# Sync queue of the convolution-attention-norm kernel: when the frames of x are loaded, relative to the strip carries and output stores

A Trainium2 kernel in raw Bass, reviewed for correctness before it was run.

## The reference

~~~python
import numpy as np
import jax
import jax.numpy as jnp
def _softmax(x, axis=-1):
    return jax.nn.softmax(x, axis=axis)
def _gelu(x):
    return jax.nn.gelu(x, approximate=True)
def _silu(x):
    return jax.nn.silu(x)
def _sigmoid(x):
    return jax.nn.sigmoid(x)
def _layernorm(x, axis=-1, eps=1e-5):
    m = jnp.mean(x, axis=axis, keepdims=True)
    v = jnp.var(x, axis=axis, keepdims=True)
    return (x - m) / jnp.sqrt(v + eps)
def _scatter_add(tgt, idx, src, axis=0):
    return tgt.at[idx].add(src)
def _segment_sum(src, seg, n):
    return jax.ops.segment_sum(src, seg, n)
kernel_name = 'mk_conv_seq_d1_conv_nchw256_4bc06a'
def setup_inputs(seed: int = 0):
    np.random.seed(seed)
    _w = jnp.asarray
    def _rec_inputs():
        import jax
        import jax.numpy as jnp
        _gk = jax.random.key(seed)
        x = 7.22e-05 + 1 * jax.random.normal(jax.random.fold_in(_gk, 1), (32, 256, 32, 32), jnp.float32)
        return x
    x = _rec_inputs()
    def _L0_conv_setup():
        import jax, jax.numpy as jnp
        import numpy as np
        T_FRAME = 8
        BN_EPS = 1e-05
        def _conv1x1(x_flat, w, b):
            return jnp.einsum('oc,ncp->nop', w, x_flat) + b[None, :, None]
        key = jax.random.key(seed)
        ks = jax.random.split(key, 9)
        N, C, H, W = (32, 256, 32, 32)
        scale = 1.0 / np.sqrt(C)
        return {'x': jax.random.normal(ks[0], (N, C, H, W), dtype=jnp.float32), 'w1': jax.random.normal(ks[1], (C, C), dtype=jnp.float32) * scale, 'b1': jax.random.normal(ks[2], (C,), dtype=jnp.float32) * 0.01, 'w2': jax.random.normal(ks[3], (C, C), dtype=jnp.float32) * scale, 'b2': jax.random.normal(ks[4], (C,), dtype=jnp.float32) * 0.01, 'w0': jax.random.normal(ks[5], (C, C), dtype=jnp.float32) * scale, 'b0': jax.random.normal(ks[6], (C,), dtype=jnp.float32) * 0.01, 'gamma': jax.random.normal(ks[7], (C,), dtype=jnp.float32) * 0.1 + 1.0, 'beta': jax.random.normal(ks[8], (C,), dtype=jnp.float32) * 0.01}
    _L0_conv_all = _L0_conv_setup()
    _L0_conv_in = {k: v for k, v in _L0_conv_all.items() if k in ('w1', 'b1', 'w2', 'b2', 'w0', 'b0', 'gamma', 'beta', )}
    del _L0_conv_all
    return {
        "x": x,
        "L0_conv_w1": _L0_conv_in["w1"],
        "L0_conv_b1": _L0_conv_in["b1"],
        "L0_conv_w2": _L0_conv_in["w2"],
        "L0_conv_b2": _L0_conv_in["b2"],
        "L0_conv_w0": _L0_conv_in["w0"],
        "L0_conv_b0": _L0_conv_in["b0"],
        "L0_conv_gamma": _L0_conv_in["gamma"],
        "L0_conv_beta": _L0_conv_in["beta"],
    }
def reference(x, L0_conv_w1, L0_conv_b1, L0_conv_w2, L0_conv_b2, L0_conv_w0, L0_conv_b0, L0_conv_gamma, L0_conv_beta):
    import jax
    import jax.numpy as jnp
    def _L0_conv_ref(x, w1, b1, w2, b2, w0, b0, gamma, beta):
        import jax, jax.numpy as jnp
        import numpy as np
        T_FRAME = 8
        BN_EPS = 1e-05
        def _conv1x1(x_flat, w, b):
            return jnp.einsum('oc,ncp->nop', w, x_flat) + b[None, :, None]
        N, C, H, W = x.shape
        T = T_FRAME
        V = N // T
        xv = x.reshape(V, T, C, H, W)
        x1 = jnp.concatenate([xv[:, :1], xv[:, :-1]], axis=1)
        x2 = jnp.concatenate([x1[:, :1], x1[:, :-1]], axis=1)
        HW = H * W
        xf = x.reshape(N, C, HW)
        x1f = x1.reshape(N, C, HW)
        x2f = x2.reshape(N, C, HW)
        phi1 = _conv1x1(x1f, w1, b1)
        phi2 = _conv1x1(x2f, w2, b2)
        phi0 = _conv1x1(xf, w0, b0)
        scores = jnp.einsum('nca,ncb->nab', phi1, phi2) * C ** (-0.5)
        attn = jax.nn.softmax(scores, axis=2)
        out = jnp.einsum('ntg,ncg->nct', attn, phi0)
        out = out.reshape(N, C, H, W)
        mean = jnp.mean(out, axis=(0, 2, 3), keepdims=True)
        var = jnp.var(out, axis=(0, 2, 3), keepdims=True)
        out = (out - mean) * jax.lax.rsqrt(var + BN_EPS)
        out = out * gamma[None, :, None, None] + beta[None, :, None, None]
        return x + out
    def _gn(v, G=32, eps=1e-5):
        B_, C_, H_, W_ = v.shape
        g = v.reshape(B_, G, C_ // G, H_, W_)
        m = jnp.mean(g, axis=(2, 3, 4), keepdims=True)
        s = jnp.var(g, axis=(2, 3, 4), keepdims=True)
        return ((g - m) / jnp.sqrt(s + eps)).reshape(v.shape)
    def _ln_c(v, eps=1e-6):
        m = jnp.mean(v, axis=1, keepdims=True)
        s = jnp.var(v, axis=1, keepdims=True)
        return (v - m) / jnp.sqrt(s + eps)
    def _ln_t(v, eps=1e-5):
        m = jnp.mean(v, axis=-1, keepdims=True)
        s = jnp.var(v, axis=-1, keepdims=True)
        return (v - m) / jnp.sqrt(s + eps)
    def _to_tokens(v):
        B_, C_, H_, W_ = v.shape
        return v.reshape(B_, C_, H_ * W_).transpose(0, 2, 1)
    def _from_tokens(t, like):
        B_, C_, H_, W_ = like.shape
        return t.transpose(0, 2, 1).reshape(B_, C_, H_, W_)
    x = _L0_conv_ref(x, L0_conv_w1, L0_conv_b1, L0_conv_w2, L0_conv_b2, L0_conv_w0, L0_conv_b0, L0_conv_gamma, L0_conv_beta)
    return x
_drawn_inputs = setup_inputs
def setup_inputs(seed=0):
    import zlib
    import numpy as np
    out = dict(_drawn_inputs(seed))
    spreads = {}
    factors = {'L0_conv_b1': 8.0, 'L0_conv_b2': 8.0, 'L0_conv_b0': 8.0, 'L0_conv_beta': 8.0}
    for name, (base, spread) in spreads.items():
        noise = np.random.default_rng([zlib.crc32(name.encode()), seed]).standard_normal(out[name].shape)
        drawn = base * np.exp(spread * noise) if base else spread * noise
        out[name] = jnp.asarray(drawn.astype(out[name].dtype))
    for name, factor in factors.items():
        out[name] = (out[name] * factor).astype(out[name].dtype)
    return out
~~~

## The kernel before

This version passed the check below.

~~~python
from contextlib import ExitStack
import numpy as np
import concourse.bass as bass
from concourse import mybir
from concourse.alu_op_type import AluOpType as ALU
ACT = mybir.ActivationFunctionType
F32 = mybir.dt.float32
F32R = mybir.dt.float32r
AX_X = mybir.AxisListType.X
P = 128
T = 8
SBUF_START = 16640
EPS = 1e-5
STEPS = T - 1
STRIPS = 8
SLOTS = STEPS * STRIPS
BLOCK = 32
CARRY = 4
LAG = 8
HEAD = 12
XRING = 3
STAGES = 2
N_STRIP = SLOTS
N_PAIR = SLOTS // 4
N_Z = 2 * STEPS
N_VAL = 4 * T
N_SPLIT = 2 * T
N_OUT = 4 * T
CARRIED = 16 * 16
def nth(v, per_video, index):
    return v * per_video + (index + 1)
def values_frame(k, last=False):
    step, strip = divmod(k, STRIPS)
    if k == SLOTS - 1:
        return None if last else T
    return step + 1 if strip == (STRIPS - 1 if step < 2 else 4) else None
def nth_by_two(v, per_video, index):
    assert per_video % 2 == 0 and index % 2 == 1
    return (v * (per_video // 2) + (index + 1) // 2) * 2
def units_of_slot(k):
    units = [("scores", k)]
    step, strip = divmod(k, STRIPS)
    if strip == STRIPS - 1:
        units += [("z", 2 * (step + 1) + m) for m in range(2)]
    frame = values_frame(k)
    if frame is not None:
        units += [("values", 4 * frame + j) for j in range(4)]
    return units
BUFFERS = 3
UNITS = [u for k in range(SLOTS) for u in units_of_slot(k)]
assert len(UNITS) % BUFFERS == 0
BUFFER = {u: n % BUFFERS for n, u in enumerate(UNITS)}
def before_in_buffer(unit):
    n = UNITS.index(unit) - BUFFERS
    kind, index = UNITS[n]
    return (kind, index) if n >= 0 else (kind, index - {"scores": N_STRIP, "z": N_Z, "values": N_VAL}[kind])
def out_quarter(k):
    step, eighth = divmod(k - LAG, STRIPS)
    return step, eighth // 4, eighth % 4 // 2, eighth % 2 == 1
def out_tiles(k):
    step, half, m, _ = out_quarter(k)
    if step == 0:
        return [(f, 4 * half + 2 * m + f) for f in range(2)]
    if step > 0:
        return [(step + 1, 4 * (step + 1) + 2 * half + m)]
    frame = step + 1 + STEPS
    return [(frame, 4 * frame + 2 * half + m - N_OUT)]
def conv_attention_norm(nc, x, w1, b1, w2, b2, w0, b0, gamma, beta, out):
    N, C, H, W = x.shape
    HW = H * W
    VIDEOS = N // T
    assert C == 2 * P and HW == STRIPS * P and N % T == 0
    SCALE = float(C) ** -0.5
    CW = C + 2
    HALF = HW // 2
    x_d = x.rearrange("n (c p) h w -> n p c (h w)", p=P)
    out_d = out.rearrange("n (c p) h w -> n p c (h w)", p=P)
    attended_d = nc.dram_tensor("attended", (N, P, 2, HW), F32, kind="Internal").ap()
    with ExitStack() as ctx:
        def sem(name):
            return ctx.enter_context(nc.semaphore(name))
        places = {}
        top = [SBUF_START]
        def sb(name, shape, dt, at=None):
            size = int(np.prod(shape[1:])) * 4
            places[name] = top[0] if at is None else at
            if at is None:
                top[0] += -(-size // 32) * 32
            return nc.alloc_sbuf_tensor_at(name, shape, dt, offset=places[name])
        def psum(name, shape):
            return ctx.enter_context(nc.psum_tensor(name, shape, F32))
        stats = sb("stats", [P, 2, 2 * N, 6], F32)
        gamma_c = sb("gamma_c", [P, 2], F32)
        beta_c = sb("beta_c", [P, 2], F32)
        weights_loaded = sem("weights_loaded")
        ident_zero = sem("ident_zero")
        ident_ready = sem("ident_ready")
        prep_mm = sem("prep_mm")
        prep_hi = sem("prep_hi")
        prep_ready = sem("prep_ready")
        x_loaded = sem("x_loaded")
        x_hi = sem("x_hi")
        x_split = sem("x_split")
        scores_done = sem("scores_done")
        max_done = sem("max_done")
        shift_done = sem("shift_done")
        exp_done = sem("exp_done")
        recip_done = sem("recip_done")
        probs_done = sem("probs_done")
        flipped = sem("flipped")
        carried = [sem(f"carried{i}") for i in range(2)]
        turned_hi = sem("turned_hi")
        turned_split = sem("turned_split")
        z_done = sem("z_done")
        z_hi = sem("z_hi")
        z_split = sem("z_split")
        values_done = sem("values_done")
        values_hi = sem("values_hi")
        values_split = sem("values_split")
        out_done = sem("out_done")
        out_copied = sem("out_copied")
        stats_done = sem("stats_done")
        out_stored = [sem(f"out_stored{i}") for i in range(STAGES)]
        xs = sb("xs", [P, XRING, 2, 2, HW], F32R)
        zs = sb("zs", [P, 2, 2, HW], F32R)
        vs = sb("vs", [P, 2, 2, STRIPS, C], F32R)
        ps = sb("ps", [P, 2, 2, HALF // BLOCK, STRIPS, BLOCK], F32R)
        Q = sb("Q", [P, 2, P // BLOCK, 2, STRIPS, BLOCK], F32)
        turned = sb("turned", [P, 2 * P // BLOCK, STRIPS, BLOCK], F32)
        probs = sb("probs", [P, HW], F32)
        stage = sb("stage", [P, STAGES, HALF], F32)
        mh = sb("mh", [P, 2, C], F32R)
        ml = sb("ml", [P, 2, C], F32R)
        wvh = sb("wvh", [P, 2, CW], F32R)
        wvl = sb("wvl", [P, 2, CW], F32R)
        r_bias = sb("r_bias", [P, 1], F32)
        b0_c = sb("b0_c", [P, 2], F32)
        u_c = sb("u_c", [P, 2], F32)
        b1_c = sb("b1_c", [P, 2], F32)
        b2_c = sb("b2_c", [P, 2], F32)
        ident = sb("ident", [P, P], F32)
        r_all = sb("r_all", [P, T, STRIPS], F32)
        negmax = sb("negmax", [P, 2], F32)
        shift = sb("shift", [P, 2], F32)
        total = sb("total", [P, 2], F32)
        inverse = sb("inverse", [P, 2], F32)
        xh, xl = xs[:, :, 0], xs[:, :, 1]
        zh, zl = zs[:, 0], zs[:, 1]
        vh, vl = vs[:, :, 0], vs[:, :, 1]
        ph, pl = ps[:, :, 0], ps[:, :, 1]
        sp = [psum(f"sp{i}", [P, 2, HALF]) for i in range(BUFFERS)]
        op = [psum(f"op{i}", [P, HALF]) for i in range(2)]
        FRAME = 2 * HW * 4
        homes = [("xs", 0), ("xs", 2), ("vs", 0), ("xs", 4), ("zs", 0), ("Q", 0), ("ps", 0), ("ps", 2)]
        RING = len(homes)
        ROUNDS = N // RING
        assert N % RING == 0
        pairs = [sb(f"pair{i}", [P, 2, 2, HW], F32, at=places[name] + k * FRAME) for i, (name, k) in enumerate(homes)]
        moments = sb("moments", [P, 2, 2], F32)
        varied = sb("varied", [P, 2], F32)
        root = sb("root", [P, 2], F32)
        guess = sb("guess", [P, 2], F32)
        error = sb("error", [P, 2], F32)
        gain = sb("gain", [P, 2], F32)
        offset = sb("offset", [P, 2], F32)
        chain = sem("chain")
        var_ready = sem("var_ready")
        root_ready = sem("root_ready")
        affine_ready = sem("affine_ready")
        pair_loaded = [sem(f"pair_loaded{i}") for i in range(RING)]
        pair_scaled = sem("pair_scaled")
        pair_summed = sem("pair_summed")
        pair_stored = [sem(f"pair_stored{i}") for i in range(RING)]
        w1_s, w2_s, w0_s = [sb(name, [P, 2, C], F32, at=places["Q"] + n * 2 * C * 4)
                            for n, name in enumerate(("w1_s", "w2_s", "w0_s"))]
        def strip_of(parts, k):
            blocks = parts.shape[1]
            first = k % 2 + (8 * (k // 2 % 2) if blocks == HALF // BLOCK else 0)
            return parts[:, first:first - k % 2 + 8:2].rearrange("p i j s -> p i (j s)")
        def arrival(k):
            return turned[:] if k // 2 % 2 == 0 else strips_landing[:, (k // 4) % 2]
        landing = sb("landing", [P, XRING, 2, 2, HW], F32, at=places["xs"])[:, :, 1]
        strips_landing = sb("strips_landing", list(ps.shape), F32, at=places["ps"])[:, :, 1]
        def span(a, b):
            return slice(a * P, b * P)
        with nc.Block() as block:
            @block.gpsimd
            def _(pool):
                nc.gpsimd.memset(ident[:], 0.0).then_inc(ident_zero, 1)
                pool.wait_ge(ident_zero, 1)
                nc.gpsimd.affine_select(out=ident[:], in_=ident[:], compare_op=ALU.not_equal, fill=1.0,
                                        base=0, pattern=[[-1, P]], channel_multiplier=1).then_inc(ident_ready, 1)
                def turned_lo_of(v, k):
                    half = (k // 4) % 2
                    pool.wait_ge(turned_hi, nth(v, N_STRIP, k))
                    nc.gpsimd.tensor_tensor(strip_of(pl[:, half], k), strip_of(arrival(k), k),
                                            strip_of(ph[:, half].bitcast(F32), k), ALU.subtract
                                            ).then_inc(turned_split, 1)
                for k in range(CARRY, HEAD):
                    turned_lo_of(0, k - CARRY)
                with pool.Fori(0, VIDEOS - 1) as v:
                    for k in range(HEAD, SLOTS):
                        turned_lo_of(v, k - CARRY)
                    for k in range(HEAD):
                        turned_lo_of(v + 1, k - CARRY)
                for k in range(HEAD, SLOTS + CARRY):
                    turned_lo_of(VIDEOS - 1, k - CARRY)
            @block.sync
            def _(sp_):
                for dst, src in ((w1_s, w1), (w2_s, w2), (w0_s, w0)):
                    sp_.dma_start(dst[:], src.rearrange("(t p) c -> p t c", p=P)).then_inc(weights_loaded, 16)
                with nc.allow_non_contiguous_dma(reason="five columns of 256 numbers"):
                    for dst, src in ((b1_c, b1), (b2_c, b2), (b0_c, b0), (gamma_c, gamma), (beta_c, beta)):
                        sp_.dma_start(dst[:], src.rearrange("(t p) -> p t", p=P)).then_inc(weights_loaded, 16)
                def load_x(v, frame):
                    sp_.dma_start(landing[:, frame % T % XRING], x_d[v * T + frame]).then_inc(x_loaded, 16)
                def carry(v, k):
                    sp_.wait_ge(flipped, nth(v, N_STRIP, k))
                    if k // 2 % 2 == 0 and not (isinstance(v, int) and nth(v, N_STRIP, k - 4) <= 0):
                        sp_.wait_ge(turned_split, nth_by_two(v, N_STRIP, k - 4))
                    to = arrival(k)
                    base = to.shape[1] - 2 * P // BLOCK if k // 2 % 2 else 0
                    for i in range(P // BLOCK):
                        for j in range(P // BLOCK):
                            sp_.dma_start(
                                to[BLOCK * j:BLOCK * (j + 1), base + 2 * i:base + 2 * i + 2],
                                Q[BLOCK * i:BLOCK * (i + 1), k // 2 % 2, j]).then_inc(carried[k // 2 % 2], 16)
                def load_pair(n, i):
                    sp_.dma_start(pairs[i][:, 0], attended_d[n]).then_inc(pair_loaded[i], 16)
                    sp_.dma_start(pairs[i][:, 1], x_d[n]).then_inc(pair_loaded[i], 16)
                def slot(v, k, first=False, last=False, tail=False):
                    step, strip = divmod(k, STRIPS)
                    if not tail:
                        if strip == 0:
                            sp_.wait_ge(z_done, nth(v, N_Z, 2 * step + 1))
                            load_x(v, step + 1)
                        if k % 4 == 1:
                            carry(v, k)
                    _, half, m, second = out_quarter(k)
                    if second and not (first and k < LAG):
                        for frame, tile in out_tiles(k):
                            n = v * T + (frame if tile >= 0 else frame - T)
                            sp_.wait_ge(out_copied, nth(v, N_OUT, tile))
                            sp_.dma_start(attended_d[n][:, m, half * HALF:(half + 1) * HALF],
                                          stage[:, tile % STAGES, :]).then_inc(out_stored[tile % STAGES], 16)
                    if k % 4 == 3 and not tail:
                        carry(v, k)
                    if k == SLOTS - 5 and not last and not tail:
                        sp_.wait_ge(x_hi, nth(v, N_SPLIT, 2 * 7))
                        load_x(v, T)
                for k in range(HEAD):
                    slot(0, k, first=True)
                with sp_.Fori(0, VIDEOS - 1) as v:
                    for k in range(HEAD, SLOTS):
                        slot(v, k)
                    for k in range(HEAD):
                        slot(v + 1, k)
                end = VIDEOS - 1
                left = {
                    STRIPS * 6: [(0, [(z_done, nth(end, N_Z, 2 * 6 + 1))])],
                    SLOTS - 3: [(1, [(values_done, nth(end, N_VAL, 4 * 7 + 3))])],
                    SLOTS: [(2, [(out_done, nth(end, N_OUT, 4 * 6 + 3))]),
                            (3, [(scores_done, VIDEOS * N_STRIP)]), (4, [])],
                    SLOTS + 3: [(5, [(c, VIDEOS * N_PAIR * CARRIED) for c in carried])],
                    SLOTS + 4: [(6, [(out_done, nth(end, N_OUT, 4 * 7 + 1))]), (7, [])],
                }
                for k in range(HEAD, SLOTS + LAG):
                    if k < SLOTS:
                        slot(end, k, last=True)
                    else:
                        slot(VIDEOS, k - SLOTS, tail=True)
                    if k == STRIPS * 6:
                        for s in out_stored:
                            sp_.wait_ge(s, 16 * end * N_OUT // STAGES)
                    for i, waits in left.get(k, []):
                        for done, count in waits:
                            sp_.wait_ge(done, count)
                        load_pair(i, i)
                for s in out_stored:
                    sp_.wait_ge(s, 16 * VIDEOS * N_OUT // STAGES)
                with sp_.Fori(1, ROUNDS) as g:
                    for i in range(RING):
                        sp_.wait_ge(pair_stored[i], 16 * g)
                        load_pair(g * RING + i, i)
            @block.tensor
            def _(pe):
                def product(outs, weights, movings, start=True, stop=True):
                    n = len(weights)
                    for c, (w_hi, w_lo) in enumerate(weights):
                        for w, part in ((w_hi, 0), (w_hi, 1), (w_lo, 0)):
                            for h, o in enumerate(outs):
                                mm = nc.tensor.matmul(o, w, movings[c][h][part],
                                                      start=start and c == 0 and part == 0 and w is w_hi,
                                                      stop=stop and c == n - 1 and w is w_lo)
                    return mm
                pe.wait_ge(weights_loaded, 16 * 8)
                pe.wait_ge(ident_ready, 1)
                for i in range(2):
                    for o in range(2):
                        nc.tensor.matmul(sp[0][:, i, 0:C], w1_s[:, o, span(i, i + 1)], w2_s[:, o, :],
                                         start=o == 0, stop=o == 1)
                for i in range(2):
                    for o in range(2):
                        nc.tensor.transpose(sp[1][:, i, span(o, o + 1)], w0_s[:, o, span(i, i + 1)], ident[:])
                for at, (w, b) in enumerate(((w2_s, b1_c), (w1_s, b2_c))):
                    for m in range(2):
                        for o in range(2):
                            nc.tensor.matmul(op[0][:, 2 * at + m:2 * at + m + 1], w[:, o, span(m, m + 1)],
                                             b[:, o:o + 1], start=o == 0, stop=o == 1)
                for o in range(2):
                    mm = nc.tensor.matmul(op[0][:, 4:5], b1_c[:, o:o + 1].to_broadcast([P, P]),
                                          b2_c[:, o:o + 1], start=o == 0, stop=o == 1)
                mm.then_inc(prep_mm, 1)
                def wait_buffer(v, unit):
                    kind, index = before_in_buffer(unit)
                    if kind == "scores":
                        if not (isinstance(v, int) and nth(v, N_STRIP, index) <= 0):
                            pe.wait_ge(exp_done, nth(v, N_STRIP, index))
                    elif kind == "z":
                        pe.wait_ge(z_split, nth(v, N_Z, index))
                    else:
                        pe.wait_ge(values_split, nth(v, N_VAL, index))
                def scores(v, k):
                    step, strip = divmod(k, STRIPS)
                    key = max(step - 1, 0) % XRING
                    wait_buffer(v, ("scores", k))
                    if strip == 0:
                        pe.wait_ge(z_split, nth(v, N_Z, 2 * step + 1))
                    a = span(strip, strip + 1)
                    halves = [slice(h * HALF, (h + 1) * HALF) for h in range(2)]
                    product([sp[BUFFER["scores", k]][:, h, :] for h in range(2)],
                            [(zh[:, c, a], zl[:, c, a]) for c in range(2)],
                            [[(xh[:, key, c, s], xl[:, key, c, s]) for s in halves] for c in range(2)]
                            ).then_inc(scores_done, 1)
                def make_z(v, frame):
                    for m in range(2):
                        index = 2 * frame + m
                        q = frame % STEPS % XRING
                        wait_buffer(v, ("z", index))
                        pe.wait_ge(x_split, nth(v, N_SPLIT, 2 * (frame if frame < STEPS else T) + 1))
                        halves = [slice(h * HALF, (h + 1) * HALF) for h in range(2)]
                        product([sp[BUFFER["z", index]][:, h, :] for h in range(2)],
                                [(mh[:, c, span(m, m + 1)], ml[:, c, span(m, m + 1)]) for c in range(2)],
                                [[(xh[:, q, c, s], xl[:, q, c, s]) for s in halves] for c in range(2)]
                                ).then_inc(z_done, 1)
                def make_values(v, frame):
                    q = frame % T % XRING
                    for j in range(4):
                        index = 4 * frame + j
                        wait_buffer(v, ("values", index))
                        pe.wait_ge(x_split, nth(v, N_SPLIT, 2 * frame + 1))
                        for i in range(2):
                            a = span(2 * j + i, 2 * j + i + 1)
                            mm = product([sp[BUFFER["values", index]][:, i, 0:CW]],
                                         [(xh[:, q, c, a], xl[:, q, c, a]) for c in range(2)],
                                         [[(wvh[:, c, :], wvl[:, c, :])] for c in range(2)])
                        mm.then_inc(values_done, 1)
                def attend(v, k):
                    step, half, m, second = out_quarter(k)
                    for frame, tile in out_tiles(k):
                        if not second:
                            if m == 0:
                                pe.wait_ge(turned_split, nth(v, N_STRIP, STRIPS * step + 4 * half + 3))
                                pe.wait_ge(values_split, nth(v, N_VAL, 4 * (step + 1) + 3 if step >= 0 else -1))
                            if not (isinstance(v, int) and nth(v, N_OUT, tile - 2) <= 0):
                                pe.wait_ge(out_copied, nth(v, N_OUT, tile - 2))
                        gs = range(4 * second, 4 * second + 4)
                        mm = product([op[tile % 2][:].rearrange("p (n s) -> p n s", s=BLOCK)],
                                     [(vh[:, frame % 2, g, span(m, m + 1)], vl[:, frame % 2, g, span(m, m + 1)])
                                      for g in gs],
                                     [[(ph[:, half, :, g, :], pl[:, half, :, g, :])] for g in gs],
                                     start=not second, stop=second)
                        if second:
                            mm.then_inc(out_done, 1)
                def slot(v, k, first=False, last=False):
                    step, strip = divmod(k, STRIPS)
                    scores(v, k)
                    if strip == STRIPS - 1 and not (last and step == STEPS - 1):
                        make_z(v, step + 1)
                    if not (first and k < LAG):
                        attend(v, k)
                    frame = values_frame(k, last)
                    if frame is not None:
                        make_values(v, frame)
                pe.wait_ge(prep_ready, 1)
                make_z(-1, STEPS)
                make_values(-1, T)
                for k in range(HEAD):
                    slot(0, k, first=True)
                with pe.Fori(0, VIDEOS - 1) as v:
                    for k in range(HEAD, SLOTS):
                        slot(v, k)
                    for k in range(HEAD):
                        slot(v + 1, k)
                for k in range(HEAD, SLOTS):
                    slot(VIDEOS - 1, k, last=True)
                for k in range(LAG):
                    attend(VIDEOS, k)
            @block.scalar
            def _(act):
                act.dma_start(landing[:, 0], x_d[0]).then_inc(x_loaded, 16)
                act.wait_ge(prep_mm, 1)
                nc.scalar.activation(mh[:], sp[0][:, :, 0:C], ACT.Copy, scale=SCALE).then_inc(prep_hi, 1)
                nc.scalar.activation(wvh[:, :, 0:C], sp[1][:, :, 0:C], ACT.Copy).then_inc(prep_hi, 1)
                def split_x(v, frame, c):
                    q = frame % T % XRING
                    act.wait_ge(x_loaded, 16 * nth(v, T, frame))
                    nc.scalar.activation(xh[:, q, c, :], landing[:, q, c, :], ACT.Copy).then_inc(x_hi, 1)
                def values_hi_of(v, frame):
                    for j in range(4):
                        act.wait_ge(values_done, nth(v, N_VAL, 4 * frame + j))
                        nc.scalar.activation(vh[:, frame % 2, 2 * j:2 * j + 2, :],
                                             sp[BUFFER["values", 4 * frame + j]][:, :, 0:C],
                                             ACT.Copy).then_inc(values_hi, 1)
                def z_hi_of(v, index):
                    for m in range(2):
                        act.wait_ge(z_done, nth(v, N_Z, index + m))
                        nc.scalar.activation(zh[:, m, :], sp[BUFFER["z", index + m]][:].rearrange("p a b -> p (a b)"),
                                             ACT.Identity, bias=u_c[:, m:m + 1]).then_inc(z_hi, 1)
                def turned_hi_of(v, k):
                    act.wait_ge(carried[k // 2 % 2], CARRIED * nth(v, N_PAIR, k // 4))
                    if k % 4 == 0 and not (isinstance(v, int) and v == 0 and k + CARRY - 1 < LAG):
                        act.wait_ge(out_done, nth(v, N_OUT, out_tiles(k + CARRY - 1)[-1][1]))
                    nc.scalar.activation(strip_of(ph[:, (k // 4) % 2], k), strip_of(arrival(k), k), ACT.Copy
                                         ).then_inc(turned_hi, 1)
                def copy_out(v, k):
                    _, _, m, second = out_quarter(k)
                    if second:
                        for _, tile in out_tiles(k):
                            act.wait_ge(out_done, nth(v, N_OUT, tile))
                            if not (isinstance(v, int) and nth(v, N_OUT, tile - STAGES) <= 0):
                                act.wait_ge(out_stored[tile % STAGES],
                                            16 * (v * (N_OUT // STAGES) + (tile - tile % STAGES) // STAGES))
                                act.wait_ge(stats_done, nth(v, N_OUT, tile - STAGES))
                            for r in range(2):
                                copy = nc.scalar.activation(
                                    stage[:, tile % STAGES, span(2 * r, 2 * r + 2)].rearrange(
                                        "p (k i s) -> p i k s", k=2, s=BLOCK),
                                    op[tile % 2][:, span(2 * r, 2 * r + 2)].rearrange(
                                        "p (i k s) -> p i k s", k=2, s=BLOCK),
                                    ACT.Identity, bias=b0_c[:, m:m + 1])
                            copy.then_inc(out_copied, 1)
                def slot(v, k, first=False, last=False):
                    step, strip = divmod(k, STRIPS)
                    act.wait_ge(shift_done, nth(v, N_STRIP, k))
                    if not (first and k < 1):
                        act.wait_ge(flipped, nth(v, N_STRIP, k - 1))
                    nc.scalar.activation(probs[:], sp[BUFFER["scores", k]][:].rearrange("p a b -> p (a b)"),
                                         ACT.Exp, bias=shift[:, k % 2:k % 2 + 1],
                                         accum_out=total[:, k % 2:k % 2 + 1]).then_inc(exp_done, 1)
                    if strip == STRIPS - 1 and not (last and step == STEPS - 1):
                        z_hi_of(v, 2 * (step + 1))
                    if not (first and k < CARRY):
                        turned_hi_of(v, k - CARRY)
                    if not (first and k < LAG):
                        copy_out(v, k)
                    frame = values_frame(k, last)
                    if frame is not None:
                        values_hi_of(v, frame)
                    if strip in (1, 2):
                        split_x(v, step + 1, strip - 1)
                    if k in (SLOTS - 3, SLOTS - 2) and not last:
                        split_x(v, T, k - (SLOTS - 3))
                for c in range(2):
                    split_x(0, 0, c)
                z_hi_of(-1, 2 * STEPS)
                values_hi_of(-1, T)
                for k in range(HEAD):
                    slot(0, k, first=True)
                with act.Fori(0, VIDEOS - 1) as v:
                    for k in range(HEAD, SLOTS):
                        slot(v, k)
                    for k in range(HEAD):
                        slot(v + 1, k)
                for k in range(HEAD, SLOTS):
                    slot(VIDEOS - 1, k, last=True)
                for k in range(LAG):
                    if k < CARRY:
                        turned_hi_of(VIDEOS, k - CARRY)
                    copy_out(VIDEOS, k)
                act.wait_ge(var_ready, 1)
                nc.scalar.activation(root[:], varied[:], ACT.Sqrt).then_inc(root_ready, 1)
                act.wait_ge(affine_ready, 1)
                def scale(n, i, g):
                    act.wait_ge(pair_loaded[i], 32 * (g + 1))
                    for c in range(2):
                        nc.scalar.activation(pairs[i][:, 0, c, :], pairs[i][:, 0, c, :], ACT.Identity,
                                             bias=offset[:, c:c + 1], scale=gain[:, c:c + 1]).then_inc(pair_scaled, 1)
                def store(n, i):
                    act.wait_ge(pair_summed, 2 * (n + 1))
                    act.dma_start(out_d[n], pairs[i][:, 0]).then_inc(pair_stored[i], 16)
                scale(0, 0, 0)
                for i in range(1, RING):
                    scale(i, i, 0)
                    store(i - 1, i - 1)
                with act.Fori(1, ROUNDS) as g:
                    for i in range(RING):
                        store(g * RING + i - 1, (i - 1) % RING)
                        scale(g * RING + i, i, g)
                store(N - 1, RING - 1)
                for i in range(RING):
                    act.wait_ge(pair_stored[i], 16 * ROUNDS)
            @block.vector
            def _(dve):
                nc.vector.memset(wvh[:, :, CW - 1:CW].bitcast(F32), 0.0)
                nc.vector.memset(wvl[:, :, CW - 1:CW].bitcast(F32), 0.0)
                dve.wait_ge(prep_mm, 1)
                nc.vector.tensor_scalar(u_c[:], op[0][:, 0:2], SCALE, None, ALU.mult)
                nc.vector.tensor_scalar(r_bias[:], op[0][:, 4:5], SCALE, None, ALU.mult)
                for j in range(2):
                    nc.vector.tensor_scalar(wvh[:, j, C:C + 1], op[0][:, 2 + j:3 + j], SCALE, None, ALU.mult
                                            ).then_inc(prep_hi, 1)
                dve.wait_ge(prep_hi, 4)
                for j in range(2):
                    nc.vector.scalar_tensor_tensor(out=wvl[:, j, C:C + 1], in0=op[0][:, 2 + j:3 + j], scalar=SCALE,
                                                   in1=wvh[:, j, C:C + 1].bitcast(F32), op0=ALU.mult, op1=ALU.subtract)
                nc.vector.scalar_tensor_tensor(out=ml[:], in0=sp[0][:, :, 0:C], scalar=SCALE, in1=mh[:].bitcast(F32),
                                               op0=ALU.mult, op1=ALU.subtract)
                nc.vector.tensor_tensor(wvl[:, :, 0:C], sp[1][:, :, 0:C], wvh[:, :, 0:C].bitcast(F32),
                                        ALU.subtract).then_inc(prep_ready, 1)
                def split_x(v, frame, c):
                    q = frame % T % XRING
                    dve.wait_ge(x_hi, nth(v, N_SPLIT, 2 * frame + c))
                    nc.vector.tensor_tensor(xl[:, q, c, :], landing[:, q, c, :], xh[:, q, c, :].bitcast(F32),
                                            ALU.subtract).then_inc(x_split, 1)
                def values_of(v, frame):
                    for j in range(4):
                        values = sp[BUFFER["values", 4 * frame + j]]
                        dve.wait_ge(values_hi, nth(v, N_VAL, 4 * frame + j))
                        nc.vector.tensor_scalar(r_all[:, frame % T, 2 * j:2 * j + 2], values[:, :, C], r_bias[:], None,
                                                ALU.add)
                        nc.vector.tensor_tensor(vl[:, frame % 2, 2 * j:2 * j + 2, :], values[:, :, 0:C],
                                                vh[:, frame % 2, 2 * j:2 * j + 2, :].bitcast(F32),
                                                ALU.subtract).then_inc(values_split, 1)
                def z_lo_of(v, index):
                    for m in range(2):
                        dve.wait_ge(z_hi, nth(v, N_Z, index + m))
                        nc.vector.scalar_tensor_tensor(
                            out=zl[:, m, :], in0=sp[BUFFER["z", index + m]][:].rearrange("p a b -> p (a b)"),
                            scalar=u_c[:, m:m + 1], in1=zh[:, m, :].bitcast(F32), op0=ALU.add,
                            op1=ALU.subtract).then_inc(z_split, 1)
                def statistics(v, k):
                    _, half, m, second = out_quarter(k)
                    if second:
                        for frame, tile in out_tiles(k):
                            n = (v * T + (frame if tile >= 0 else frame - T)) * 2 + half
                            dve.wait_ge(out_copied, nth(v, N_OUT, tile))
                            nc.vector.bn_stats(stats[:, m, n, :], stage[:, tile % STAGES, :]).then_inc(stats_done, 1)
                def slot(v, k, first=False, last=False):
                    step, strip = divmod(k, STRIPS)
                    two = slice(k % 2, k % 2 + 1)
                    r = r_all[:, step, strip:strip + 1]
                    dve.wait_ge(scores_done, nth(v, N_STRIP, k))
                    nc.vector.tensor_reduce(negmax[:, two], sp[BUFFER["scores", k]][:].rearrange("p a b -> p (a b)"),
                                            AX_X, ALU.max, negate=True).then_inc(max_done, 1)
                    if strip == 0:
                        dve.wait_ge(values_split, nth(v, N_VAL, 4 * step + 3))
                    dve.wait_ge(max_done, nth(v, N_STRIP, k))
                    nc.vector.scalar_tensor_tensor(out=shift[:, two], in0=negmax[:, two], scalar=r, in1=r,
                                                   op0=ALU.subtract, op1=ALU.add).then_inc(shift_done, 1)
                    dve.wait_ge(exp_done, nth(v, N_STRIP, k))
                    nc.vector.reciprocal(inverse[:, two], total[:, two]).then_inc(recip_done, 1)
                    dve.wait_ge(recip_done, nth(v, N_STRIP, k))
                    nc.vector.tensor_scalar(probs[:], probs[:], inverse[:, two], None, ALU.mult).then_inc(probs_done, 1)
                    dve.wait_ge(probs_done, nth(v, N_STRIP, k))
                    if not (isinstance(v, int) and nth(v, N_PAIR, k // 4 - 1) <= 0):
                        dve.wait_ge(carried[k // 2 % 2], CARRIED * nth(v, N_PAIR, k // 4 - 1))
                    nc.vector.transpose(Q[:, k // 2 % 2, :, k % 2].rearrange("p jj j s -> p j jj s"), probs[:]
                                        ).then_inc(flipped, 1)
                    if strip == STRIPS - 1 and not (last and step == STEPS - 1):
                        z_lo_of(v, 2 * (step + 1))
                    if not (first and k < LAG):
                        statistics(v, k)
                    frame = values_frame(k, last)
                    if frame is not None:
                        values_of(v, frame)
                    if strip in (1, 2):
                        split_x(v, step + 1, strip - 1)
                    if k in (SLOTS - 3, SLOTS - 2) and not last:
                        split_x(v, T, k - (SLOTS - 3))
                for c in range(2):
                    split_x(0, 0, c)
                z_lo_of(-1, 2 * STEPS)
                values_of(-1, T)
                for k in range(HEAD):
                    slot(0, k, first=True)
                with dve.Fori(0, VIDEOS - 1) as v:
                    for k in range(HEAD, SLOTS):
                        slot(v, k)
                    for k in range(HEAD):
                        slot(v + 1, k)
                for k in range(HEAD, SLOTS):
                    slot(VIDEOS - 1, k, last=True)
                for k in range(LAG):
                    statistics(VIDEOS, k)
                links = [0]
                def link(ins):
                    links[0] += 1
                    ins.then_inc(chain, 1)
                    dve.wait_ge(chain, links[0])
                dve.wait_ge(stats_done, VIDEOS * N_OUT)
                for c in range(2):
                    link(nc.vector.bn_aggr(moments[:, c, :], stats[:, c, :, :].rearrange("p n s -> p (n s)")))
                nc.vector.tensor_scalar(varied[:], moments[:, :, 1], EPS, None, ALU.add).then_inc(var_ready, 1)
                dve.wait_ge(root_ready, 1)
                link(nc.vector.reciprocal(guess[:], root[:]))
                for _ in range(2):
                    link(nc.vector.tensor_tensor(error[:], guess[:], guess[:], ALU.mult))
                    link(nc.vector.tensor_tensor(error[:], error[:], varied[:], ALU.mult))
                    link(nc.vector.tensor_scalar(error[:], error[:], -0.5, 1.5, ALU.mult, ALU.add))
                    link(nc.vector.tensor_tensor(guess[:], guess[:], error[:], ALU.mult))
                link(nc.vector.tensor_tensor(gain[:], guess[:], gamma_c[:], ALU.mult))
                link(nc.vector.tensor_tensor(error[:], gain[:], moments[:, :, 0], ALU.mult))
                nc.vector.tensor_tensor(offset[:], beta_c[:], error[:], ALU.subtract).then_inc(affine_ready, 1)
                with dve.Fori(0, ROUNDS) as g:
                    for i in range(RING):
                        for c in range(2):
                            dve.wait_ge(pair_scaled, 2 * (g * RING + i) + c + 1)
                            nc.vector.tensor_tensor(pairs[i][:, 0, c, :], pairs[i][:, 0, c, :], pairs[i][:, 1, c, :],
                                                    ALU.add).then_inc(pair_summed, 1)
_INS = ["x", "L0_conv_w1", "L0_conv_b1", "L0_conv_w2", "L0_conv_b2", "L0_conv_w0", "L0_conv_b0", "L0_conv_gamma",
        "L0_conv_beta"]
def kernel(**inputs):
    import numpy as _np
    import concourse.bacc as _bacc
    from concourse import mybir as _mybir
    from concourse.bass_utils import run_bass_kernel_spmd as _run
    nc = _bacc.Bacc("TRN2", target_bir_lowering=False, num_devices=1)
    arrays, args = {}, []
    for name in _INS:
        a = _np.ascontiguousarray(inputs[name])
        arrays[f"in_{name}_dram"] = a
        args.append(nc.dram_tensor(f"in_{name}_dram", a.shape, _mybir.dt.from_np(a.dtype), kind="ExternalInput").ap())
    y = nc.dram_tensor("out_0_dram", inputs["x"].shape, _mybir.dt.float32, kind="ExternalOutput").ap()
    conv_attention_norm(nc, *args, y)
    r = _run(nc, [arrays], core_ids=[0])
    return r.results[0]["out_0_dram"]
~~~

## The change

The kernel keeps three frames of x in a ring and loads each new frame once the products that still need the old occupant of its ring entry have finished. This version issues that load at the end of the last strip of a step, ahead of that strip's sixteen carry transfers, instead of at the start of the next step. Frame 1 of the first video is requested as soon as frame 0 has landed, and frame 1 of each later video is requested at the end of the video before it. The aim is for the frame to be on its way earlier, so that its split does not wait behind small transfers.

~~~diff
--- before.py
+++ after.py
@@ -230,11 +230,8 @@
                     sp_.dma_start(pairs[i][:, 1], x_d[n]).then_inc(pair_loaded[i], 16)
                 def slot(v, k, first=False, last=False, tail=False):
                     step, strip = divmod(k, STRIPS)
                     if not tail:
-                        if strip == 0:
-                            sp_.wait_ge(z_done, nth(v, N_Z, 2 * step + 1))
-                            load_x(v, step + 1)
                         if k % 4 == 1:
                             carry(v, k)
                     _, half, m, second = out_quarter(k)
                     if second and not (first and k < LAG):
@@ -242,13 +239,18 @@
                             n = v * T + (frame if tile >= 0 else frame - T)
                             sp_.wait_ge(out_copied, nth(v, N_OUT, tile))
                             sp_.dma_start(attended_d[n][:, m, half * HALF:(half + 1) * HALF],
                                           stage[:, tile % STAGES, :]).then_inc(out_stored[tile % STAGES], 16)
-                    if k % 4 == 3 and not tail:
-                        carry(v, k)
                     if k == SLOTS - 5 and not last and not tail:
                         sp_.wait_ge(x_hi, nth(v, N_SPLIT, 2 * 7))
                         load_x(v, T)
+                    if strip == STRIPS - 1 and not (last and step == STEPS - 1) and not tail:
+                        sp_.wait_ge(z_done, nth(v, N_Z, 2 * (step + 1) + 1))
+                        load_x(v, step + 2 if step < STEPS - 1 else T + 1)
+                    if k % 4 == 3 and not tail:
+                        carry(v, k)
+                sp_.wait_ge(x_hi, 1)
+                load_x(0, 1)
                 for k in range(HEAD):
                     slot(0, k, first=True)
                 with sp_.Fori(0, VIDEOS - 1) as v:
                     for k in range(HEAD, SLOTS):
~~~

## The check

The check is the build for the chip, then a run in the instruction-level simulator with its race detector on. The run must end, and the outputs must be finite and agree with the reference within bounds. The ways it can end:

A. it passes
B. a data race: two accesses to the same memory (SBUF, PSUM or DRAM) that nothing orders, a PSUM bank conflict among them
C. a semaphore race: a wait that different increments can meet, or an increment or clear that is not ordered with a wait and can change what the wait sees
D. deadlock or hang: instructions wait on each other for ever, whether the build finds the cycle, the simulator stops, or the run times out
E. NaN or inf turns up in an output or on the way
F. wrong values: finite, but they differ from the reference by more than the check allows
G. a read of memory that was never written or still holds another tile's data, or an access out of bounds
H. the build refuses the kernel: no space, an operand or instruction that the hardware rules do not allow, or a check of the builder such as low-precision accumulation
I. the chip stops the program with an error

## The review, before the run

Only the sync queue changes. The questions are which frames are loaded, what orders each load after the old ring entry's readers, whether `x_loaded` still counts one frame at a time, and whether the new program order can form a cycle.

**Which frames.** Inside a video the loads are frame 2 at k=7, then 3, 4, 5, 6, 7 at k=15, 23, 31, 39, 47. Frame T follows at k=51 and `T + 1` at k=55. `load_x(v, T + 1)` reads `x_d[v*8+9]`, which is frame 1 of video v+1, into entry 9%8%3 = 1, as before. With v at most 2 in the loop the index is at most 25. Video 0 gets frame 1 from the new `load_x(0, 1)`. The last video stops at frame 7 because of `not last` at k=51 and `not (last and step == STEPS - 1)` at k=55, and the tail is guarded by `not tail`. No frame is dropped or loaded twice.

**Wait values.** The old wait for step s was v·14+2s+2. The new one, issued in step s−1, has the same value. Across the video edge, `nth(v, N_Z, 15)` is 14v+16 = 14(v+1)+2, also equal.

**Reuse of ring entries.** For s from 2 to 6, frame s+1 replaces frame s−2, whose last reader is `scores` in step s−1, strip 7. PE issues `make_z(v, s)` after those scores. The Trainium skill's TensorE page says matmuls complete in program order, so `z_done` covers them.
- Frame 9 replaces frame 7, whose values are made at k=52, before z at k=55.
- Frame T replaces frame 6, whose readers end with z(6) at k=47. The sync queue waited for that z before loading frame 7.
- Frame T now precedes `carry(51)`, so the `flipped` wait no longer covers it. It does not need that wait.
- The first frame 1 enters an entry never used before.
- ACT's write of `xh` follows `x_loaded`, so it inherits the same order.

**`x_loaded`.** The skill's DMA page warns about two transfers in flight on one semaphore.
- Load s+1 follows z(s), which needs `x_split` of frame s, so frame s has landed.
- Load T follows `x_hi` of frame 7; load 9 follows z of frame T.
- The new first load waits `x_hi >= 1`, which ACT raises only after `x_loaded >= 16`. Without that wait the ACT-issued frame 0 and this load would overlap.

**Place of least trust.** ACT waits on `x_loaded >= 16` again for c=1 of frame 0, and frame 1's increments are unordered with that repeated wait. Those increments are ordered after frame 0's full 16, and ACT has already seen 16, so no other increment can satisfy the wait. The old version holds the same pattern. In video 0, `carry(7)` can increment `carried[1]` while ACT repeats its wait for 256 in `turned_hi_of(0, 3)`.

**Deadlock.**
- The first `x_hi` wait needs ACT to pass `prep_mm`, which needs the weights (already queued on sync) and `ident`. Nothing later on sync is involved.
- At k=7 of video 0, z(1) needs `x_split` = 4 from the frame 1 load, and `exp_done` for strips 5 and 6. ACT reaches exp(6) after `turned_hi_of(1)`, which needs only `carry(1)`. `carry(7)` is first needed by `turned_hi_of(6)` in ACT slot 10.
- At every other strip 7 the store comes first and waits on `out_copied`. ACT performs that copy after `z_hi_of`, which already waited for the same z, so the new wait is met on arrival.
- At k=51, `x_hi` of frame 7 comes from ACT slot 49, also before the copy the store awaits.

**Carry into `strips_landing`.** The odd carry relies on the preceding store's `out_copied` to know that PE has finished with that half of `ps`. The store still precedes it, for example at k=11 for half 0 and k=15 for half 1.

**Safe by inspection.** `pair` loads over `xs` keep their own waits. No PSUM bank, operand shape, dtype or arithmetic changes. The symbolic expressions are of kinds already used.

Chances: A 93%, B 2%, C 2%, D 1%, E 0.3%, F 0.7%, G 0.4%, H 0.4%, I 0.2%.

Forecast: A

## The result

The version passed the check.

## An earlier try

An earlier version of this change failed with a data race:

~~~text
RaceCondition: Single-core race (core 0)
WRITE(landing_93) without proper synchronization with prior op READ(xs_52) which is PE instruction #1941, but this WRITE is only synchronized with PE instructions through #1938. The current op is SDMA packets on HWDGE queue of SP (qSPDynamicHW) engines 0,1,2,3,4,5,6,7,8,9,10,11,12,13,14,15 (#476 on engine 0).
Prior Instruction I-4452 :  PE Matmult out=[dt.float32@sp2_set:[[1024, 128], [1, 258]]] in=[dt.float32r@wvh_62_set:[[516, 128], [1, 258]], dt.float32r@xs_52_set+2048:[[12288, 128], [1, 128]]] start_tensor_calc=False stop_tensor_calc=False tile_size=(128, 128) tile_position=(0, 0) 
Current Instruction I-1294 :  SP DMACopy wait:S[z_done]>=R[SP_tmp_1291] out=[dt.float32@landing_93_set+2048:[[12288, 128], [1024, 2], [1, 1024]], R64[SP_bcreg0_lo:SP_bcreg0_hi]] in=[dt.float32@in_x_dram_set:R[SP_tmp_1229][[1024, 128], [131072, 2], [1, 1024]], R64[SP_bcreg0_lo:SP_bcreg0_hi]] queue=qSPDynamicHW mode=Copy oob_is_err=True cce_op=AluOpType.bypass single_packet=False ant_dge_precooked=True  update:S[x_loaded]+=16
~~~

From that version to this one:

~~~diff
--- before.py
+++ after.py
@@ -245,7 +245,7 @@
                         load_x(v, T)
                     if strip == STRIPS - 1 and not (last and step == STEPS - 1) and not tail:
                         sp_.wait_ge(z_done, nth(v, N_Z, 2 * (step + 1) + 1))
-                        load_x(v, step + 2)
+                        load_x(v, step + 2 if step < STEPS - 1 else T + 1)
                     if k % 4 == 3 and not tail:
                         carry(v, k)
                 sp_.wait_ge(x_hi, 1)
~~~

## Which parts matter

Each of these was run through the same check:

- the change without its part at lines 234 to 236 (from `if strip == 0:`) of the kernel before: failed with a data race ("RaceCondition: Single-core race (core 0) / WRITE(landing_93) without proper synchronization with prior op WRITE(landing_93) that updates x_loaded to 32, but this WRITE only waited on x_loaded >= 16. Both are SDMA packets (numbered per (queue, engine) ring, over the whole run, in the order their producers registered them): prior is packets on HWDGE queue of SP (qSPDynamicHW) engines 0,1,2,3,4,5,6,7,8,9,10,11,12,13,14,15 (#8 on engine 0); current is packets on HWDGE queue of SP (qSPDynamicHW) engines 0,1,2,3,4,5,6,7,8,9,10,11,12,13,14,15 (#9 on engine 0): ")
- the change without its part at lines 246 to 247 (from `if k % 4 == 3 and not tail:`) of the kernel before: failed with a data race ("RaceCondition: Single-core race (core 0) / WRITE(strips_landing_94) without proper synchronization with prior op WRITE(strips_landing_94) that updates carried1 to 16, but this WRITE only waited on carried1 >= 0. Both are SDMA packets (numbered per (queue, engine) ring, over the whole run, in the order their producers registered them): prior is packets on HWDGE queue of SP (qSPDynamicHW) engines 0,1,2,3,4,5,6,7,8,9,10,11,12,13,14,15 (#25 on engine 0); current is packets on HWDGE queue of SP (qSPDynamicHW) engines 0,1,2,3,4,5,6,7,8,9,10,11,12,13,14,15 (#41")
- the change without its part at lines 251 to 251 (from `for k in range(HEAD):`) of the kernel before: deadlocked ("DeadlockException: Deadlock detected! / simulate(): machine quiescent with 61 timeline(s) still parked — deadlock: /   core 0 I-104: parked on SemWait { wait: SyncWait { sync_type: semaphore, id: 118, ant_name: Some("turned_hi"), wait_mode: sem_ge_imm, wait_value: Some(1), wait_reg: None }, receive_overhead_ns: 35 }")

## Why

The change moves the loads of x. It stays correct because each load still waits for the last reader of its ring entry, and because only one frame at a time is in flight on `x_loaded`.

**The edge between videos.** The ring entry is `frame % T % XRING`.
- At k=55, `load_x(v, step + 2 if step < STEPS - 1 else T + 1)` asks for frame 9, which goes to entry 1.
- Entry 1 held frame 7, whose values PE makes in slot 52. The wait in front of the load is for z index 15, which PE makes in slot 55, so it covers that reader.

The earlier try wrote `load_x(v, step + 2)`, which at step 6 is frame 8, that is T again.
- Frame T goes to entry 0 and was already loaded at k=51, so this was a second write over it.
- PE's slot 55 runs `scores`, `make_z`, `attend`, then `make_values(v, T)`, which reads entry 0 after the awaited z.
- The report's offset `xs_52_set+2048` is the low part of entry 0. The write lands at the same offset, `landing_93_set+2048`.
- Its limit, "only synchronized with PE instructions through #1938", fits the code. The store's `out_copied` wait covers the twelve matmuls of `attend`. The third matmul of `make_values` is the first to take `xl` as its weight, which is #1941.

That try also never loaded frame 1 of the later videos. No run reached what that would have caused.

**Ring entries inside a video.** At the end of step s−1, for s from 2 to 6, frame s+1 replaces frame s−2. `scores` of that step is the old frame's last reader, and it comes before `make_z(v, s)` in PE's program. The wait `nth(v, N_Z, 2 * (step + 1) + 1)` has the same value as the old strip-0 wait, at the video edge too: 14v+16 is 14(v+1)+2.

**One load for each frame.** With the old `if strip == 0:` part kept, frame 1 of video 0 was written twice, first by `load_x(0, 1)` and again in slot 0. The second write's own wait was for the z of frame 0, which does not depend on the first write. The run failed with "updates x_loaded to 32, but this WRITE only waited on x_loaded >= 16". The deletion and the insertion belong together.

**One carry for each pair.** With the old `if k % 4 == 3` lines kept as well, the carry of k=3 was issued twice. The report numbers #25 and #41 are sixteen apart, the number of transfers in one carry.

**The inserted block.** It holds the strip-7 load, the moved carry and the first `load_x(0, 1)`. Without all of it the run deadlocked.
- The printed waiter, on `turned_hi` at 1, is Pool's first `turned_lo_of(0, 0)`.
- The increment it needs comes from ACT's `turned_hi_of` in slot 4.
- Earlier in ACT's code, slot 1's `split_x(0, 1, 0)` waits for `x_loaded` at 32.
- Sync's only remaining frame load is in slot 51. Sync stops before that, in slot 5, at `carry(0, 5)`: its `flipped` wait for 6 needs DVE, and DVE stands in slot 1's `split_x`, waiting for the `x_hi` that ACT cannot raise.

The message prints only Pool's wait; the rest is read from the code.

**No cycle from the earlier wait.** At k=7 of video 0, z(1) needs the frame 1 load, already issued, and the exponentials of strips 5 and 6. ACT first needs `carry(7)` in slot 10. At later strip 7s, the store's `out_copied` comes from a copy that ACT makes after `z_hi_of`, which waited for the same z.

**Not settled.** Leaving out only `sp_.wait_ge(x_hi, 1)` was not run; by the code it could put frames 0 and 1 in flight together on `x_loaded`. Putting the load after the moved carry was not run. No timing is shown.

## On a chip

The pass does not show that the frame arrives sooner on a chip. The Trainium skill's DMA page says transfers from all issuing queues share the same 16 engines and interleave, so the gain depends on real queue behaviour that nothing shown here measures. The ordering rests on semaphores in the code, which keeps one frame load in flight on `x_loaded`, as that page requires.

## The review in hindsight

The forecast was right. The deciding step was the count of frames at the video edge: "`load_x(v, T + 1)` reads `x_d[v*8+9]`, which is frame 1 of video v+1, into entry 9%8%3 = 1", followed by "Frame 9 replaces frame 7, whose values are made at k=52, before z at k=55." That is exactly where the earlier try failed, with frame T and entry 0 in place of frame 9 and entry 1.

"No frame is dropped or loaded twice" agrees with the pass, and the run that kept the old load shows that this check caught a frame loaded twice there, where nothing ordered the two writes. The deadlock reasoning agrees with the pass. That frames 0 and 1 could overlap without the `x_hi` wait follows from the code, since nothing else orders the two loads, but no run shown isolates it.

## What to carry to other kernels

When a load into a ring is moved across a step boundary, recompute the frame, the ring entry and the last reader at the wrap between outer trips, since an index that is right inside the trip can name an entry still being read there. Check that no reader of the old data stands after the awaited product in that engine's program, since the wait does not cover a later reader. Confirm that each moved transfer is issued exactly once, as a copy left at the old place can write the same bytes again with nothing to order the two.
